# A change to a kernel

A Trainium2 kernel in raw Bass. Each change is traced through the code before it is run; then its result is given, and at the end why.

## The inputs

From the reference program:

~~~python
kernel_name = 'mk_conv_preact_d4_conv_nchw64_r2_ab813c'
~~~

The reference program's inputs, by name, type and shape:

~~~text
x: float32 [16, 32, 32, 32]
L0_conv_codebooks: float32 [8, 512, 32]
L1_conv_w_hidden: float32 [192, 32]
L1_conv_b_hidden: float32 [192]
L1_conv_w_dw: float32 [192, 3, 3]
L1_conv_b_dw: float32 [192]
L1_conv_w_proj: float32 [32, 64]
L1_conv_b_proj: float32 [32]
L1_conv_ln_w: float32 [64]
L1_conv_ln_b: float32 [64]
L2_conv_w_ud: float32 [32, 32, 9]
L2_conv_b_ud: float32 [32]
L2_conv_w_du: float32 [32, 32, 9]
L2_conv_b_du: float32 [32]
L2_conv_w_lr: float32 [32, 32, 9]
L2_conv_b_lr: float32 [32]
L2_conv_w_rl: float32 [32, 32, 9]
L2_conv_b_rl: float32 [32]
L3_conv_w_off: float32 [18, 32, 3, 3]
L3_conv_b_off: float32 [18]
L3_conv_g_gn_off: float32 [18]
L3_conv_b_gn_off: float32 [18]
L3_conv_w_dsc: float32 [32, 32, 9, 1]
L3_conv_b_dsc: float32 [32]
L3_conv_g_gn: float32 [32]
L3_conv_b_gn: float32 [32]
~~~

## The kernel

This version passes the check below. Parts that the changes do not touch are left out, as marked.

~~~python
from contextlib import ExitStack
import concourse.bass as bass
from concourse import mybir
F32 = mybir.dt.float32
BF16 = mybir.dt.bfloat16
F16 = mybir.dt.float16
U32 = mybir.dt.uint32
ALU = mybir.AluOpType
ACT = mybir.ActivationFunctionType
AX_X = mybir.AxisListType.X
P = 128
B, C, H, W = 16, 32, 32, 32
G = P // C
J = B // G
HW = H * W
BANK = 512
EPS = 1e-5
START = 1
NC, K = 8, 512
HALF = HW // 2
PAIRED = K // 2
CHUNKS = PAIRED // P
TT = HALF // P
TILES = TT * G
UNITS = 2 * J
ALL = UNITS * NC
PARTS = 3
GROUPS = (3, 3, 3, 3, 2, 2)
SLOTS = len(GROUPS)
FIRST = [sum(GROUPS[:k]) for k in range(SLOTS)]
END = [sum(GROUPS[:k + 1]) for k in range(SLOTS)]
WIDE = max(GROUPS)
MISC = 2 * WIDE
SPREAD, PICK = MISC, MISC + 1
# ... lines 35 to 37 left out
DRAIN = 5
LATE_HOTS = (G - 2 + G, G - 2 + G + 2 * G)
LOWEST = -3.0e38
# ... lines 41 to 46 stand in the diff
        def t(name, shape, dt=F32):
            return ctx.enter_context(nc.sbuf_tensor("l0_" + name, shape, dt))
        semaphores = []
        def sem(name):
            semaphores.append(ctx.enter_context(nc.semaphore("l0_" + name)))
            return semaphores[-1]
# ... lines 53 to 64 left out
        ct_slot = t("ct_slot", [P, 2, K])
# ... lines 66 to 72 left out
        top = t("top", [P, 2, TILES])
        idx8 = t("idx8", [P, 2, TILES, 8], U32)
        idx16 = t("idx16", [P, 2, TILES], F16)
# ... lines 76 to 102 left out
        s_gain = sem("gain")
        s_top = sem("top")
# ... lines 105 to 120 left out
        s_out = sem("out")
        s_later = sem("later_weights")
        s_alone = sem("alone")
# ... lines 124 to 129 stand in the diff
            v = w - n
            if isinstance(v, int) and not 0 <= v < ALL:
                return None
            return v, (i - n) % UNITS, par if i >= n else 1 - par
        def periods(period, drain):
            for w in range(ALL):
                stage, i = divmod(w, UNITS)
                period(w, i, True, stage % 2, (stage + 1) // 2 if stage else None)
            for i in range(drain):
                period(ALL + i, i, False, 0, None)
        block = ctx.enter_context(nc.Block())
        @block.sync
        def _(sp):
            def load_x(j):
                for g in range(G):
                    sp.dma_start(X[C * g:C * g + C, j * HW:(j + 1) * HW],
# ... lines 146 to 158 left out
            for name in L1_WEIGHTS:
                sp.dma_start(w1[name][:], io[name]).then_inc(s_later, 16)
# ... lines 161 to 165 left out
            for s in range(1, NC):
                if s >= 2:
                    sp.wait_ge(s_score, START + (s - 1) * (UNITS * TILES))
                sp.dma_start(ct_slot[:, s % 2, :], ct[:, s - 1, :]).then_inc(s_slot[s % 2], 16)
# ... lines 170 to 175 left out
            sp.wait_ge(s_later, START + 16 * len(L1_WEIGHTS))
# ... lines 177 to 179 left out
        def _(pe):
            pe.wait_ge(s_square, START + 2)
            pe.wait_ge(s_first, START + 16 * (1 + len(FIRST_CONSTS)))
            for a in range(2):
                mm = pe.matmul(ps[:, 0, :], csq_w[:, a, :], squares[:, a, :], start=(a == 0), stop=(a == 1))
            mm.then_inc(s_csqp, 1)
# ... lines 186 to 189 left out
            def scores(w, i, par, k):
# ... lines 191 to 193 left out
                if k >= 2:
                    pe.wait_ge(s_top, START + w * TILES + END[k - 2])
                elif not isinstance(w, int) or w > 0:
                    pe.wait_ge(s_top, START + w * TILES + (END[k + SLOTS - 2] - TILES))
                for n in range(FIRST[k], END[k]):
                    rows = slice(C * (n % G), C * (n % G) + C)
# ... lines 200 to 202 left out
                for n in range(FIRST[k], END[k]):
                    rows = slice(C * (n % G), C * (n % G) + C)
# ... lines 205 to 208 left out
            def spread(v, i, g):
# ... lines 210 to 215 left out
                for tt in range(TT):
                    n = G * tt + g
                    mm = pe.matmul(ps[:, SPREAD, P * tt:P * (tt + 1)],
                                   idx16[:, i % 2, n:n + 1].to_broadcast([P, P]), ident16[:],
                                   start=True, stop=True)
                mm.then_inc(s_ibp, 1)
            def pick(i, par, kind, c):
                for a in range(PARTS):
                    for g in range(G):
                        mm = pe.matmul(ps[C * g:C * g + C, PICK, :],
# ... lines 226 to 228 left out
                return mm
            def period(w, i, scoring, par, use):
# ... lines 231 to 233 left out
                for k in range(SLOTS):
                    if scoring:
                        scores(w, i, par, k)
                    if k == 0 and mid:
                        v, vi, vp = mid
                        if scoring or w == ALL:
                            pe.wait_ge(s_near, START + v * G + G)
                        else:
                            pe.wait_ge(s_near, START + (ALL - 2) * G + 2)
                            pe.wait_ge(s_last, START + LATE_HOTS[v - (ALL - 2)])
# ... lines 244 to 251 left out
                    if k == 1 and mid:
                        v, vi, vp = mid
                        if scoring or w == ALL:
# ... lines 255 to 267 left out
                    if k == 5 and late:
# ... lines 269 to 271 left out
                            pe.wait_ge(s_off, START + mid[0] + 1)
                        else:
                            pe.wait_ge(s_sign, START + v)
                        pe.matmul(ps[:, PICK, :], block_ones[:], product[:, vi % 2, :],
                                  start=True, stop=True).then_inc(s_side, 1)
            periods(period, DRAIN)
        @block.scalar
        def _(act):
            act.dma_start(csq_w[:], io["csq_w"]).then_inc(s_first, 16)
            for name in FIRST_CONSTS:
                act.dma_start(const[name][:], io[name]).then_inc(s_first, 16)
            for g in range(G):
                act.dma_start(ct_slot[C * g:C * g + C, 0, :], io["codes_t"][0]).then_inc(s_ct0, 16)
# ... lines 285 to 291 left out
            nc.scalar.copy(row_slot[:, 0, :], pick_csq[:, 0, :]).then_inc(s_row, 1)
            nc.scalar.copy(stage_row[:], pick_csq[:]).then_inc(s_row, 1)
            act.wait_ge(s_first, START + 16 * (1 + len(FIRST_CONSTS)))
            def deviation(n, js):
                act.wait_ge(s_gn[n], START + 3 * len(js))
                nc.scalar.activation(std[:, js.start:js.stop], mv[:, js.start:js.stop, 1], ACT.Sqrt,
# ... lines 298 to 307 left out
            def period(w, i, scoring, par, use):
                early, fresh, mid, late = (back(w, i, par, n) for n in (1, 2, 3, 4))
                if isinstance(w, int) and w == ALL + 2:
                    act.wait_ge(s_next, START + 3)
                    nc.scalar.activation(nstd[:, 0:1], nmv[:, 0:1, 1], ACT.Sqrt, bias=eps[:]).then_inc(s_next_std, 1)
                for k in range(SLOTS):
                    if scoring:
                        at = WIDE * (k % 2)
                        act.wait_ge(s_score, START + w * TILES + END[k])
                        nc.scalar.activation(gain[:, at:at + GROUPS[k], :], ps[:, at:at + GROUPS[k], PAIRED:],
                                             ACT.Relu).then_inc(s_gain, 1)
# ... lines 319 to 321 left out
                    if k == 1 and mid:
# ... lines 323 to 326 left out
                        nc.scalar.copy(step[:, vi % KEPT, :], ps[:, PICK, :]).then_inc(s_step, 1)
                    if k == 1 and early:
                        v, vi, vp = early
                        act.wait_ge(s_found, START + v * TILES + TILES)
                        nc.scalar.copy(idx16[:, vi % 2, :], idx8[:, vi % 2, :, 0]).then_inc(s_idx, 1)
                    if k >= 2 and early:
                        v, vi, vp = early
                        act.wait_ge(s_ibp, START + v * G + (k - 1))
                        nc.scalar.copy(ib16[:, vi % 2, k - 2, :], ps[:, SPREAD, :]).then_inc(s_ib, 1)
# ... lines 336 to 350 left out
        def _(pool):
# ... lines 352 to 373 left out
            for edge in (0, W + 1):
                nc.gpsimd.memset(xpad[:, :, 1:H + 1, edge:edge + 1], 0.0).then_inc(s_border, 1)
# ... lines 376 to 389 left out
            def period(w, i, scoring, par, use):
                early, fresh, mid, done = (back(w, i, par, n) for n in (1, 2, 3, 5))
                if done:
# ... lines 393 to 395 left out
                    nc.gpsimd.tensor_tensor(signed[:], signed[:], step[:, vi % KEPT, :],
                                            ALU.mult).then_inc(s_signed, 1)
# ... lines 398 to 417 left out
                if mid:
# ... lines 419 to 421 left out
                    nc.gpsimd.tensor_tensor(product[:, vi % 2, :], res[:, vi, :], step[:, vi % KEPT, :],
                                            ALU.mult).then_inc(s_product, 1)
# ... lines 424 to 429 stand in the diff
                dve.wait_ge(s_x[j], START + 16 * G)
                for h in range(2):
                    at = j * HW + h * HALF
                    nc.vector.bn_stats(stats[:, j, h, :], X[:, at:at + HALF]).then_inc(s_gn[n], 1)
            def gather(n, js):
                dve.wait_ge(s_gn[n], START + 2 * len(js))
                for j in js:
                    nc.vector.bn_aggr(mv[:, j, :], stats[:, j]).then_inc(s_gn[n], 1)
            def invert(n, js):
                dve.wait_ge(s_std, START + n + 1)
                nc.vector.reciprocal(rstd[:, js.start:js.stop], std[:, js.start:js.stop]).then_inc(s_gn[n], 1)
                dve.wait_ge(s_gn[n], START + 3 * len(js) + 1)
            def normalise(j):
                for h in range(2):
                    at = j * HW + h * HALF
                    nc.vector.tensor_scalar(res[:, 2 * j + h, :], X[:, at:at + HALF], mv[:, j, 0:1],
                                            rstd[:, j:j + 1], ALU.subtract, ALU.mult).then_inc(s_res, 1)
# ... lines 447 to 459 left out
            nc.vector.tensor_tensor(squares[:], squares[:], squares[:], ALU.mult).then_inc(s_square, 1)
# ... lines 461 to 464 left out
            nc.vector.tensor_tensor(ct_slot[:, 0, PAIRED:], ct_slot[:, 0, PAIRED:], ct_slot[:, 0, :PAIRED],
# ... lines 466 to 472 left out
            nc.vector.scalar_tensor_tensor(out=csq_left[:], in0=csq[:], scalar=const["part_mask"][:, 0:1],
                                           in1=ps[:, 0, :], op0=ALU.mult, op1=ALU.add).then_inc(s_csq, 1)
# ... lines 475 to 477 left out
            nc.vector.scalar_tensor_tensor(out=csq_left[:], in0=csq[:], scalar=const["part_mask"][:, 1:2],
                                           in1=csq_left[:], op0=ALU.mult, op1=ALU.add).then_inc(s_csq, 1)
# ... lines 480 to 487 left out
            def period(w, i, scoring, par, use):
                early, mid = (back(w, i, par, n) for n in (1, 3))
                for k in range(SLOTS):
                    if k == 0 and early:
                        dve.wait_ge(s_top, START + early[0] * TILES + TILES)
                        dve.sem_inc(s_alone, 1)
                    if k and scoring:
                        dve.wait_ge(s_top, START + w * TILES + END[k - 1])
# ... lines 496 to 525 left out
            def leave(i):
                dve.wait_ge(s_res, START + ALL + i + 1)
                xi = X[:, i * HALF:(i + 1) * HALF]
                nc.vector.tensor_tensor(xi, xi, res[:, i, :], ALU.subtract).then_inc(s_out, 1)
# ... lines 530 to 535 left out
            def next_image():
# ... lines 537 to 539 left out
                nc.vector.tensor_scalar(xpad[:, 0, 1:H + 1, 1:W + 1],
                                        X[:, 0:HW].rearrange("p (y x) -> p y x", x=W),
                                        nmv[:, 0, 0:1], nrstd[:, 0:1], ALU.subtract, ALU.mult).then_inc(s_next_x, 1)
            def drain(w, i, scoring, par, use):
# ... lines 544 to 546 left out
                if early:
                    dve.wait_ge(s_top, START + early[0] * TILES + TILES)
# ... lines 549 to 558 left out
                if i == 0:
                    for e in range(UNITS - DRAIN):
                        leave(e)
                if mid:
# ... lines 563 to 568 left out
                    nc.vector.tensor_tensor(product[:, vi % 2, :], res[:, vi, :], step[:, vi % KEPT, :],
                                            ALU.mult).then_inc(s_product, 1)
# ... lines 571 to 574 left out
                if done:
                    leave(done[1])
# ... lines 577 to 579 left out
PATCH = 8
PAIRS = H // PATCH
TOKT = HW // P
HID = 6 * C
QC = 2 * C
PADW = W + 2
TAPS_OF = ((0, 1, 2, 3), (4, 5, 6, 7))
REST = C + 4 * 3
CONV_BANKS = (0, 6)
OUT_BANK = 2
PIX = PATCH * PATCH
PRODS = 4 + 4 * (PIX - 4) // 2
L1_WEIGHTS = ("l1_wh", "l1_wd", "l1_fa", "l1_fb", "l1_fc", "l1_lnw", "l1_lnb", "l1_wp", "l1_bp")
def block_l1(nc, ps, X, io, const, w1, next1, next2):
    START = 0
    xpad, stats, mv, std, rstd = (next1[name] for name in ("xpad", "stats", "mv", "std", "rstd"))
    nstats, nmv, nstd, nrstd = (next2[name] for name in ("stats", "mv", "std", "rstd"))
    ident, eps = const["ident"], const["eps"]
    with ExitStack() as ctx:
        def t(name, shape, dt=F32):
            return ctx.enter_context(nc.sbuf_tensor("l1_" + name, shape, dt))
        semaphores = []
        def sem(name):
            semaphores.append(ctx.enter_context(nc.semaphore("l1_" + name)))
            return semaphores[-1]
        xt = t("xt", [P, 3, 3, HW])
# ... lines 606 to 612 stand in the diff
        msum = t("msum", [P, TOKT])
        mean = t("mean", [P, TOKT])
        cen = t("cen", [P, TOKT, QC])
        sq = t("sq", [P, TOKT, QC])
        vsum = t("vsum", [P, TOKT])
        pstd = t("pstd", [P, TOKT])
        prstd = t("prstd", [P, TOKT])
# ... lines 620 to 626 stand in the diff
        s_next_std = sem("next_std")
        s_next_xn = sem("next_xn")
        s_tail = sem("tail")
        s_std = sem("std")
        s_xn = sem("xn")
# ... lines 632 to 657 left out
            return INSIDE_LOADS + TAP_LOADS * (j + (g > 0))
        def lay_tap(copy, n, j):
            kx, ky = divmod(n, 3)
# ... lines 661 to 667 stand in the diff
                src = xpad[0:C, 0, ky:ky + H, kx:kx + W].rearrange("p (a r) (b c) -> p a b r c", r=PATCH, c=PATCH)
                if n < 8:
                    dst = xi[C * (n % 4):C * (n % 4) + C, n // 4, 0, :]
                    copy(dst.rearrange("p (a b r c) -> p a b r c", a=PAIRS, b=PAIRS, r=PATCH),
                         src).then_inc(s_direct[e], 1)
                else:
                    for u in range(2):
                        dst = xr[PIX * u:PIX * u + C, 0, :].rearrange("p (a b r c) -> p a b r c", a=PAIRS, b=PAIRS // 2,
                                                                      r=PATCH)
                        copy(dst, src[:, :, 2 * u:2 * u + 2]).then_inc(s_direct[e], 1)
        block = ctx.enter_context(nc.Block())
        @block.sync
        def _(sp):
# ... lines 681 to 683 left out
            def tap(g, n):
                kx, ky = divmod(n, 3)
                rows = slice(C * g, C * g + C)
                if n < 8:
                    sp.dma_start(xi[C * (n % 4):C * (n % 4) + C, n // 4, g, :],
                                 xt[rows, kx, ky, :]).then_inc(s_xi[g], 16)
                else:
                    halves = xt[rows, kx, ky, :].rearrange("p (a u t) -> p u a t", u=2, t=P)
# ... lines 692 to 710 left out
                    for n in range(9):
                        tap(g, n)
            for g in range(G):
# ... lines 714 to 726 stand in the diff
                    if done:
                        pe.wait_ge(s_qkv, START + done - 1 + py % 2)
                    for n in range(2):
                        for u in range(2):
                            at = P * (2 * py + u)
                            pe.matmul(ps[:, CONV_BANKS[py % 2] + u, 0:HID], xi[:, n, g, at:at + P], wc[:, n, :],
                                      start=(n == 0), stop=False)
                for py in (2 * pair, 2 * pair + 1):
                    for u in range(2):
                        rows = slice(PIX * u, PIX * u + REST)
                        mm = pe.matmul(ps[:, CONV_BANKS[py % 2] + u, 0:HID], xr[rows, g, P * py:P * (py + 1)],
                                       wc[rows, 2, :], start=False, stop=True)
                    mm.then_inc(s_conv, 1)
            def dft(g, j, first):
# ... lines 741 to 746 left out
                for m, at in ((fa, 0), (fb, QC)):
                    if at and (not first or g >= 2):
                        pe.wait_ge(s_yt, START + j * G + (g - 1))
                    for h in range(2):
                        rows = slice(PIX * h, PIX * (h + 1))
                        pe.matmul(ps[0:PRODS, 2 + 2 * h + (at > 0), :], m[rows, :],
                                  qkv[rows, g, :, at:at + QC], start=True, stop=True).then_inc(s_dft, 1)
            def inverse(g, j):
                pe.wait_ge(s_prod, START + j * (2 * G) + (2 * g + 2))
                for h in range(2):
                    mm = pe.matmul(ps[PIX * h:PIX * (h + 1), 4, :], fc[:], prod[:, h, :],
                                   start=True, stop=True)
                mm.then_inc(s_inv, 1)
            def turn(g, j, next_dft=True):
# ... lines 761 to 766 left out
                for py in range(PAIRS):
                    mm = pe.transpose(ps[:, 5, P * py:P * (py + 1)],
                                      y[3][:, 2 * py:2 * py + 2, :].rearrange("p t c -> p (t c)"), ident[:])
                mm.then_inc(s_tr, 1)
            def project(j):
                pe.wait_ge(s_yt, START + (j + 1) * G)
                for g in range(G):
                    for u in range(2):
                        rows = slice(QC * u, QC * (u + 1))
                        mm = pe.matmul(ps[C * g:C * g + C, OUT_BANK + u, :], wp[rows, :], yt[rows, g, :],
                                       start=True, stop=True, skip_group_check=True)
                mm.then_inc(s_proj, 1)
# ... lines 779 to 798 left out
        def _(act):
# ... lines 800 to 802 left out
            def copy_qkv(g, j, pairs):
                for py in pairs:
# ... lines 805 to 807 left out
                    nc.scalar.copy(qkv[:, g, 2 * py:2 * py + 2, :], ps[:, at:at + 2, 0:HID]).then_inc(s_qkv, 1)
            def copy_yt(g, j):
                act.wait_ge(s_tr, START + j * G + (g + 1))
                act.wait_ge(s_proj, START + j)
                nc.scalar.copy(yt[:, g, :], ps[:, 5, :]).then_inc(s_yt, 1)
# ... lines 813 to 822 left out
            for j in range(J):
                for g in range(G):
                    ahead = (g + 1, j) if g + 1 < G else (0, j + 1) if j + 1 < J else None
                    behind = (g - 1, j) if g else (G - 1, j - 1) if j else None
                    for h in range(2):
                        act.wait_ge(s_dft, START + j * (4 * G) + (4 * g + h + 1))
                        act.wait_ge(s_prod, START + j * (2 * G) + (max(0, 2 * g - 1 + h) if g else 0))
                        nc.scalar.copy(qf[:, h, :], ps[0:PRODS, 2 + 2 * h, :]).then_inc(s_qf, 1)
# ... lines 831 to 846 left out
                    if j + 1 < J:
# ... lines 848 to 851 left out
                        for n in range(3 * g, min(3 * g + 3, ACT_TAPS)):
                            lay_tap(nc.scalar.copy, n, j + 1).then_inc(s_xta, 1)
# ... lines 854 to 856 left out
        def _(pool):
            direct(nc.gpsimd.tensor_copy, "pool")
            pool.sem_inc(s_pool, 3 * G)
            for j in range(J):
                for g in range(G):
# ... lines 862 to 865 left out
                    nc.gpsimd.tensor_tensor(sq[:], cen[:], cen[:], ALU.mult).then_inc(s_pool, 1)
                    pool.wait_ge(s_ln, START + j * (G * LN_STEPS) + (g * LN_STEPS + 6))
                    nc.gpsimd.tensor_tensor(y[1][:], y[0][:], lnw[:, None, :].to_broadcast([P, TOKT, QC]),
                                            ALU.mult).then_inc(s_pool, 1)
                    pool.wait_ge(s_ln, START + j * (G * LN_STEPS) + (g * LN_STEPS + 7))
                    pool.wait_ge(s_tr, START + j * G + g)
                    nc.gpsimd.tensor_tensor(y[3][:], y[2][:], v, ALU.mult).then_inc(s_pool, 1)
# ... lines 873 to 879 stand in the diff
                for h in range(2):
                    at = j * HW + h * HALF
# ... lines 882 to 888 left out
            for j in range(1, J):
                nc.vector.tensor_scalar(xpad[:, j, 1:H + 1, 1:W + 1],
                                        X[:, j * HW:(j + 1) * HW].rearrange("p (y x) -> p y x", x=W),
                                        mv[:, j, 0:1], rstd[:, j:j + 1], ALU.subtract,
                                        ALU.mult).then_inc(s_xn, 1)
            dve.wait_ge(s_xn, START + J - 1)
            def add_output(j):
                xj = X[:, bass.ds(j * HW, HW)].rearrange("p (a r b c) -> p b a r c", r=PATCH, b=PAIRS, c=PATCH)
                for u in range(2):
                    dve.wait_ge(s_biased, START + j * 2 + (u + 1))
                    src = biased[:, u, :].rearrange("p (a x r c) -> p x a r c", x=2, r=PATCH, c=PATCH)
                    for x in range(2):
                        nc.vector.tensor_tensor(xj[:, 2 * u + x], xj[:, 2 * u + x], src[:, x],
                                                ALU.add).then_inc(s_out, 1)
            def next_moments(j):
                dve.wait_ge(s_out, START + PAIRS * (j + 1))
                for h in range(2):
                    at = j * HW + h * HALF
# ... lines 907 to 909 left out
            def next_image(j):
# ... lines 911 to 913 left out
                nc.vector.tensor_scalar(flat[:, j, 0:HW], X[:, j * HW:(j + 1) * HW], nmv[:, j, 0:1],
                                        nrstd[:, j:j + 1], ALU.subtract, ALU.mult).then_inc(s_next_xn, 1)
            flat = xpad.rearrange("p j y x -> p j (y x)")
            IMAGES = {(3, 2): 0, (0, 3): 1}
            for j in range(J):
                for g in range(G):
                    last = (g, j) == (G - 1, J - 1)
                    for h in range(2):
                        dve.wait_ge(s_dft, START + j * (4 * G) + (4 * g + h + 3))
                        dve.wait_ge(s_qf, START + j * (2 * G) + (2 * g + h + 1))
                        nc.vector.tensor_tensor(prod[:, h, :], qf[:, h, :], ps[0:PRODS, 3 + 2 * h, :],
                                                ALU.mult).then_inc(s_prod, 1)
# ... lines 926 to 932 left out
                    nc.vector.tensor_scalar(mean[:], msum[:], 1.0 / QC, None, ALU.mult).then_inc(s_ln, 1)
# ... lines 934 to 936 left out
                    if last:
                        dve.wait_ge(s_ln, START + j * (G * LN_STEPS) + (base + 3))
                        nc.vector.tensor_tensor(sq[:], cen[:], cen[:], ALU.mult).then_inc(s_tail, 1)
# ... lines 940 to 963 left out
                    if last:
                        dve.wait_ge(s_ln, START + j * (G * LN_STEPS) + (base + 7))
                        dve.wait_ge(s_tr, START + j * G + g)
                        nc.vector.tensor_tensor(y[3][:], y[2][:], qkv[:, g, :, 2 * QC:3 * QC],
                                                ALU.mult).then_inc(s_tail, 1)
# ... lines 969 to 979 left out
BLK = W // G
ROW = BLK + 2
SHIFTS = (-1, 0, 1)
STEPS = H - 1
# ... lines 984 to 990 left out
def block_l2(nc, ps, X, io, const, w3, ahead, s_xi, next2, xn):
    START = 0
    stats, mv, std, rstd = (next2[name] for name in ("stats", "mv", "std", "rstd"))
    last = J - 1
    ident, eps = const["ident"], const["eps"]
    xz, xi, xstats, xmv, xstd, xrstd = (ahead[name] for name in ("xz", "xi", "xstats", "xmv", "std", "rstd"))
    with ExitStack() as ctx:
        def t(name, shape, dt=F32):
            return ctx.enter_context(nc.sbuf_tensor("l2_" + name, shape, dt))
        def sem(name):
            return ctx.enter_context(nc.semaphore("l2_" + name))
        rows = t("rows", [P, H, B, ROW])
# ... lines 1003 to 1009 left out
        s_xn = sem("xn")
        s_later = sem("later_weights")
        s_zero = sem("zero")
        s_turned = sem("turned")
        s_left = {e: sem("left_" + e) for e in ("act", "dve")}
# ... lines 1015 to 1020 left out
        def line(d, n, shift=0):
            seq = rows if d < 2 else columns
            return seq[:, n, :, 1 + shift:1 + shift + BLK]
        def scan(d, step):
            for i in range(STEPS):
                step(d, i, (STEPS * d + i) % 2, STEPS * d + i)
        def current(d, i):
# ... lines 1028 to 1046 stand in the diff
        def _(sp):
            sp.dma_start(wt[:], io["l2_w"]).then_inc(s_in, 16)
            sp.dma_start(bias[:], io["l2_b"]).then_inc(s_in, 16)
            for name in L3_WEIGHTS:
                sp.dma_start(w3[name][:], io[name]).then_inc(s_later, 16)
            sp.wait_ge(s_in, START + 32)
            sp.wait_ge(s_later, START + 16 * len(L3_WEIGHTS))
            sp.wait_ge(s_zero, START + 1)
            sp.wait_ge(s_next_xz, START + 1)
            load_columns(sp, xz, xi, 0, range(0, 2), PIECES[0], s_xi[0])
        @block.gpsimd
        def _(pool):
# ... lines 1059 to 1065 stand in the diff
        def _(pe):
            def part(n):
# ... lines 1068 to 1083 stand in the diff
                z = [ps[m, parity, 0:P].rearrange("p (b x) -> p b x", b=B) for m in outs]
                pe.wait_ge(s_line, START + max(n, 1))
                for u in range(2):
                    pe.matmul(z[u], ident[:, outs[u]], line(d, current(d, i)), start=True, stop=False)
                pe.wait_ge(s_line, START + n + 1)
                for k, shift in enumerate(SHIFTS):
                    for u in range(2):
                        mm = pe.matmul(z[u], wt[:, d, k, outs[u]], line(d, previous(d, i), shift), start=False,
                                       stop=(k == len(SHIFTS) - 1))
                mm.then_inc(s_z, 1)
# ... lines 1094 to 1096 left out
            for half in range(2):
                for r in range(G):
                    for q in range(G):
                        at = 1 + BLK // 2 * half
# ... lines 1101 to 1107 stand in the diff
            for half in range(2):
                for g in range(G):
                    for r in range(G):
                        b = J * g + 2 * half
                        mm = move(2 * r + half, r, g, columns[part(r), :, b:b + 2, 1:1 + BLK].rearrange("p x j y -> p j y x"))
                mm.then_inc(s_turned, 1)
        @block.scalar
        def _(act):
# ... lines 1116 to 1124 stand in the diff
            load_columns(act, xz, xi, 0, range(2, G), PIECES[0], s_xi[1])
        @block.vector
        def _(dve):
            dve.sem_inc(s_line, 1)
            for h in range(2):
                at = last * HW + h * HALF
# ... lines 1131 to 1133 left out
            dve.wait_ge(s_std, START + 1)
            nc.vector.reciprocal(rstd[:, last:], std[:, last:]).then_inc(s_gn, 1)
            dve.wait_ge(s_gn, START + 4)
# ... lines 1137 to 1144 stand in the diff
                row = line(d, current(d, i))
# ... lines 1146 to 1162 stand in the diff
            for r in range(G):
                add_output(0, r)
            dve.wait_ge(s_out, START + G)
# ... lines 1166 to 1174 left out
            nc.vector.tensor_scalar(xz[:, 0, 1:H + 1, 1:W + 1], X[:, 0:HW].rearrange("p (y x) -> p y x", x=W),
                                    xmv[:, 0, 0:1], xrstd[:, 0:1], ALU.subtract, ALU.mult).then_inc(s_next_xz, 1)
# ... lines 1177 to 1190 left out
ROWS = H // 2
TERMS, SUMS, RAMPS, CUMS = 6, 6, 3, 2
SIDE, CUM, RAMP, ACC = 0, 1, 3, 6
PARTIALS = 2 * C
FIRST_OF = [next(n for n, it in enumerate(ITEMS) if it[0] == k) for k in POINTS]
LAST_OF = [max(n for n, it in enumerate(ITEMS) if it[0] == k) for k in POINTS]
RAMP_OF = {}
for _n, (_k, _m) in enumerate(ITEMS):
# ... lines 1199 to 1203 left out
SHIFTED = (H + 2) * PADW - 2
UPPER = (ROWS + 2) * PADW
PIECES = (slice(0, UPPER), slice(UPPER, SHIFTED))
# ... lines 1207 to 1209 left out
def block_l3(nc, ps, X, io, const, w3, ahead, s_xi, out):
    START = 0
    eps = const["eps"]
    xz, xi, xstats, xmv, std, rstd = (ahead[name] for name in ("xz", "xi", "xstats", "xmv", "std", "rstd"))
    with ExitStack() as ctx:
        def t(name, shape, dt=F32):
            return ctx.enter_context(nc.sbuf_tensor("l3_" + name, shape, dt))
        def sem(name):
            return ctx.enter_context(nc.semaphore("l3_" + name))
# ... lines 1219 to 1253 left out
        s_left = sem("left")
# ... lines 1255 to 1283 left out
        def _(pe):
# ... lines 1285 to 1289 left out
            def offset_conv(j, h, kys, bank=SIDE):
                for ky in kys:
# ... lines 1292 to 1296 left out
                    for g in range(G):
                        at = (ky + ROWS * h) * PADW
                        rows = xi[:, g, at:at + ROWS * PADW].rearrange("p (y x) -> p y x", x=PADW)
                        mm = pe.matmul(grid(ps[C * g:C * g + C, bank, :]), w_off[:, ky, :], rows[:, :, 0:W],
# ... lines 1301 to 1317 left out
            def accumulate(operands, first, last):
                for q, (k, values) in enumerate(operands):
                    for r in range(2):
                        rows = slice(PARTIALS * r, PARTIALS * (r + 1))
                        mm = pe.matmul(grid(ps[PARTIALS * q:PARTIALS * (q + 1), ACC + r, :]), w_dsc[rows, k, rows],
# ... lines 1323 to 1335 left out
            def join(p):
                pe.wait_ge(s_partial, START + 2 * p + 2)
                for r in range(2):
                    mm = pe.matmul(ps[PARTIALS * r:PARTIALS * (r + 1), SIDE, :], stack[:], partial[:, r, :],
# ... lines 1340 to 1409 left out
        def _(act):
# ... lines 1411 to 1414 left out
            def copy_raw(norm, j, h):
# ... lines 1416 to 1423 left out
                bank = ACC if norm == 0 and j == 0 and h == 1 else SIDE
# ... lines 1425 to 1527 left out
        def _(pool):
            a, b = MID, MID + W
            def extend(j):
                image = xe[:, j]
# ... lines 1532 to 1582 left out
        def _(dve):
# ... lines 1584 to 1640 left out
            for p in range(PASSES):
                j, h = divmod(p, 2)
                for n, (k, m) in enumerate(ITEMS):
# ... lines 1644 to 1648 left out
                    for e in range(2):
# ... lines 1650 to 1656 left out
                        dst = grid(term[:, q % TERMS, :])
# ... lines 1658 to 1723 left out
def lay_out(inputs, np):
# ... lines 1725 to 1738 left out
    part, stage = lane % C // NC, lane % NC
# ... lines 1740 to 1744 left out
    wh, wdw = np.asarray(inputs["L1_conv_w_hidden"]), np.asarray(inputs["L1_conv_w_dw"])
# ... lines 1746 to 1751 left out
    for n, taps in enumerate(TAPS_OF):
        a["l1_wh"][:, n] = np.tile(wh.T, (4, 1))
# ... lines 1754 to 1770 left out
    for d, n in enumerate(names):
        by_tap = np.asarray(inputs["L2_conv_w_" + n]).transpose(2, 1, 0)
        for k, shift in enumerate(SHIFTS):
# ... lines 1774 to 1800 left out
    for c, k in enumerate(POINTS):
# ... lines 1802 to 1805 left out
    at = np.arange(P)
# ... lines 1807 to 1812 left out
def build_program(nc, io, out):
    with ExitStack() as ctx:
        def t(name, shape, dt=F32):
            return ctx.enter_context(nc.sbuf_tensor(name, shape, dt))
        X = t("X", [P, J * HW])
        ps = ctx.enter_context(nc.psum_tensor("ps", [P, 8, BANK], F32))
        const = {name: t("c_" + name, list(io[name].shape), io[name].dtype) for name in CONSTS}
        moments = lambda name: {"stats": t(name + "_stats", [P, J, 2, 6]), "mv": t(name + "_mv", [P, J, 2]),
# ... lines 1821 to 1826 stand in the diff
            block_l0(nc, ps, X, io, const, w1, next1)
            block_l1(nc, ps, X, io, const, w1, next1, next2)
        w3 = {name: t("w_" + name, list(io[name].shape), F32) for name in L3_WEIGHTS}
        ahead = {"xz": t("l3_xz", [P, J, H + 2, PADW]), "xi": t("l3_xi", [3 * C, G, (H + 2) * PADW]),
# ... lines 1831 to 1833 left out
        block_l2(nc, ps, X, io, const, w3, ahead, s_xi, next2, next1["xpad"].rearrange("p j y x -> p j (y x)"))
        block_l3(nc, ps, X, io, const, w3, ahead, s_xi, out)
def kernel(**inputs):
# ... lines 1837 to 1843 left out
    out = nc.dram_tensor("out", (B, C, H, W), F32, kind="ExternalOutput").ap()
# ... lines 1845 to 1847 left out
~~~

## The check

Each version is built for the chip and then run in the instruction-level simulator with its race detector on. The run must end, and the outputs must be finite and agree with the reference within bounds. A version can fail by a data race, a semaphore race, a deadlock, NaN or inf, wrong values, a read of memory that it has not written, or a refusal by the build. The simulator fills memory that was never written with NaN and refuses most reads of bytes that still belong to an earlier tile.

## Change 1, to the kernel above

~~~diff
--- before.py
+++ after.py
@@ -41,6 +41,7 @@
 def block_l0(nc, ps, X, io, const, w1, next1):
     START = 0
     xpad, nstats, nmv, nstd, nrstd = (next1[name] for name in ("xpad", "stats", "mv", "std", "rstd"))
+    wc = next1["wc"]
     ident16, iota, eps = const["ident16"], const["iota"], const["eps"]
     minus_iota, one, block_ones = const["minus_iota"], const["one"], const["block_ones"]
     with ExitStack() as ctx:
@@ -124,6 +125,7 @@
         s_next = sem("next_stats")
         s_next_std = sem("next_std")
         s_next_x = sem("next_image")
+        s_wc = sem("combined_weights")
         s_border = sem("next_border")
         FARS = {e: [g for g in range(G) if FAR[g] == e] for e in sorted(set(FAR))}
         def back(w, i, par, n):
@@ -424,6 +426,9 @@
                 if early:
                     near(early[0], early[1], 1)
             periods(period, 0)
+            pool.wait_ge(s_later, START + 16 * len(L1_WEIGHTS))
+            nc.gpsimd.tensor_tensor(wc[:], w1["l1_wd"][:], w1["l1_wh"][:], ALU.mult).then_inc(s_wc, 1)
+            pool.wait_ge(s_wc, START + 1)
         @block.vector
         def _(dve):
             def measure(n, j):
@@ -606,7 +611,7 @@
         xi = t("xi", [P, 2, G, HW])
         xr = t("xr", [PIX + REST, G, HALF])
         wh, wd, fa, fb, fc, lnw, lnb, wp, bp = (w1[name] for name in L1_WEIGHTS)
-        wc = t("wc", [P, 3, HID])
+        wc = next1["wc"]
         qkv = t("qkv", [P, G, TOKT, HID])
         qf = t("qf", [PRODS, 2, BANK])
         prod = t("prod", [PRODS, 2, BANK])
@@ -620,7 +625,6 @@
         y = [t(f"y{i}", [P, TOKT, QC]) for i in range(4)]
         yt = t("yt", [P, G, BANK])
         biased = t("biased", [P, 2, BANK])
-        s_wc = sem("wc")
         s_gn = sem("gn_rest")
         s_direct = {e: sem("direct_" + e) for e in ("act", "dve", "pool")}
         s_next = sem("next_stats")
@@ -661,7 +665,7 @@
             image = xpad[:, bass.ds(j, 1), ky:ky + H, kx:kx + W].rearrange("p j y x -> p (j y) x")
             src = image.rearrange("p (a r) (b c) -> p a b r c", r=PATCH, c=PATCH)
             return copy(xt[:, kx, ky, :].rearrange("p (a b r c) -> p a b r c", a=PAIRS, b=PAIRS, r=PATCH), src)
-        DIRECT = {"act": (0, 1, 2), "dve": (3, 4, 5, 6, 8), "pool": (7,)}
+        DIRECT = {"act": (0, 1, 2, 3), "dve": (4, 5, 6, 8), "pool": (7,)}
         def direct(copy, e):
             for n in DIRECT[e]:
                 kx, ky = divmod(n, 3)
@@ -714,13 +718,12 @@
                 sp.wait_ge(s_xi[g], START + loads(g, J - 1))
         @block.tensor
         def _(pe):
-            pe.wait_ge(s_wc, START + 1)
             def conv(g, j, pair):
                 if pair == 0:
                     pe.wait_ge(s_xi[g], START + loads(g, j))
                     if g == 0 and j == 0:
-                        pe.wait_ge(s_direct["act"], START + 3)
-                        pe.wait_ge(s_direct["dve"], START + 6)
+                        pe.wait_ge(s_direct["act"], START + 4)
+                        pe.wait_ge(s_direct["dve"], START + 5)
                         pe.wait_ge(s_direct["pool"], START + 1)
                 done = (j * G + g) * PAIRS + 2 * pair
                 for py in (2 * pair, 2 * pair + 1):
@@ -873,7 +876,6 @@
         @block.vector
         def _(dve):
             direct(nc.vector.tensor_copy, "dve")
-            nc.vector.tensor_tensor(wc[:], wd[:], wh[:], ALU.mult).then_inc(s_wc, 1)
             for n in range(FIRST_ACT_TAPS, 9):
                 lay_tap(nc.vector.tensor_copy, n, 0).then_inc(s_xtd, 1)
             for j in range(1, J):
@@ -1028,19 +1030,24 @@
             return i + 1 if d % 2 == 0 else STEPS - 1 - i
         def previous(d, i):
             return i if d % 2 == 0 else STEPS - i
-        def bank(turn, n, half):
+        def bank(n, half):
             z = ps[:, 2 * n + half, :]
-            if turn == 0:
-                b = J * n + 2 * half
-                return z.rearrange("p (j y x) -> p j y x", j=2, y=H), \
-                    rows[:, :, b:b + 2, 1:1 + BLK].rearrange("p y j x -> p j y x")
             first = 4 * BLK // 2 * half + n
             return z.rearrange("p (x b y) -> p x b y", x=BLK // 2, b=B), \
                 columns[:, first:first + 4 * (BLK // 2 - 1) + 1:4, :, 1:1 + BLK]
+        FIRST_TURN = (slice(0, 2), slice(2, 3), slice(3, 4))
+        def leave_first(copy, e, piece, wait):
+            wait(s_turned, START + piece + 1)
+            js = FIRST_TURN[piece]
+            for n in ((0, 1) if e == "dve" else (2, 3)):
+                at = HALF // 2 * (js.start % 2)
+                z = ps[:, 2 * n + js.start // 2, at:at + HALF // 2 * (js.stop - js.start)]
+                copy(rows[:, :, J * n + js.start:J * n + js.stop, 1:1 + BLK].rearrange("p y j x -> p j y x"),
+                     z.rearrange("p (j y x) -> p j y x", y=H, x=BLK)).then_inc(s_left[e], 1)
         def leave(copy, e, turn, half, wait):
-            wait(s_turned, START + 2 * turn + half + 1)
+            wait(s_turned, START + 2 * turn + half + 2)
             for n in ((0, 1) if e == "dve" else (2, 3)):
-                src, dst = bank(turn, n, half)
+                src, dst = bank(n, half)
                 copy(dst, src).then_inc(s_left[e], 1)
         block = ctx.enter_context(nc.Block())
         @block.sync
@@ -1059,7 +1066,7 @@
             for seq in (rows, columns):
                 for edge in (0, ROW - 1):
                     nc.gpsimd.memset(seq[:, :, :, edge:edge + 1], 0.0).then_inc(s_border, 1)
-            pool.wait_ge(s_turned, START + 2)
+            pool.wait_ge(s_turned, START + 3)
             nc.gpsimd.memset(xz[:], 0.0).then_inc(s_zero, 1)
             pool.wait_ge(s_zero, START + 1)
         @block.tensor
@@ -1068,16 +1075,18 @@
                 return slice(C * n, C * n + C)
             def move(dst, n, q, moving):
                 return pe.matmul(ps[part(q), dst, :], ident[part(n), part(n)], moving, start=True, stop=True)
-            for half in range(2):
-                if half:
+            for piece, js in enumerate(FIRST_TURN):
+                if piece == 2:
                     pe.wait_ge(s_xn, START + 1)
                 for q in range(G):
                     for g in range(G):
-                        image = xn[part(g), 2 * half:2 * half + 2, 0:HW].rearrange("p j (y x q) -> p q j y x", q=G, x=BLK)
-                        mm = move(2 * g + half, g, q, image[:, q])
+                        image = xn[part(g), js, 0:HW].rearrange("p j (y x q) -> p q j y x", q=G, x=BLK)
+                        half, at = js.start // 2, HALF // 2 * (js.start % 2)
+                        mm = pe.matmul(ps[part(q), 2 * g + half, at:at + HALF // 2 * (js.stop - js.start)],
+                                       ident[part(g), part(g)], image[:, q], start=True, stop=True)
                 mm.then_inc(s_turned, 1)
             for e in s_left:
-                pe.wait_ge(s_left[e], START + 4)
+                pe.wait_ge(s_left[e], START + 6)
             pe.wait_ge(s_in, START + 32)
             def step(d, i, parity, n):
                 outs = [slice(m, m + P // 2) for m in (0, P // 2)]
@@ -1101,7 +1110,7 @@
                         mm = move(2 * q + half, q, r, rows[part(q), r::4, :, at:at + BLK // 2].rearrange("p y b x -> p x b y"))
                 mm.then_inc(s_turned, 1)
             for e in s_left:
-                pe.wait_ge(s_left[e], START + 8)
+                pe.wait_ge(s_left[e], START + 10)
             for d in range(2, DIRS):
                 scan(d, step)
             pe.wait_ge(s_line, START + DIRS * STEPS + 1)
@@ -1116,9 +1125,10 @@
             act.wait_ge(s_gn, START + 3)
             nc.scalar.activation(std[:, last:], mv[:, last:, 1], ACT.Sqrt, bias=eps[:]).then_inc(s_std, 1)
             act.wait_ge(s_border, START + 4)
-            for turn in range(2):
-                for half in range(2):
-                    leave(nc.scalar.copy, "act", turn, half, act.wait_ge)
+            for piece in range(3):
+                leave_first(nc.scalar.copy, "act", piece, act.wait_ge)
+            for half in range(2):
+                leave(nc.scalar.copy, "act", 1, half, act.wait_ge)
             act.wait_ge(s_next, START + 3)
             nc.scalar.activation(xstd[:, 0:1], xmv[:, 0:1, 1], ACT.Sqrt, bias=eps[:]).then_inc(s_next_std, 1)
             act.wait_ge(s_next_xz, START + 1)
@@ -1137,8 +1147,8 @@
             nc.vector.tensor_scalar(xn[:, last, 0:HW], X[:, last * HW:], mv[:, last, 0:1], rstd[:, last:],
                                     ALU.subtract, ALU.mult).then_inc(s_xn, 1)
             dve.wait_ge(s_border, START + 4)
-            for half in range(2):
-                leave(nc.vector.tensor_copy, "dve", 0, half, dve.wait_ge)
+            for piece in range(3):
+                leave_first(nc.vector.tensor_copy, "dve", piece, dve.wait_ge)
             def step(d, i, parity, n):
                 dve.wait_ge(s_z, START + n + 1)
                 z = ps[:, parity, 0:P].rearrange("p (b x) -> p b x", b=B)
@@ -1146,17 +1156,17 @@
                 nc.vector.scalar_tensor_tensor(out=row, in0=z, scalar=bias[:, d:d + 1], in1=row,
                                                op0=ALU.add, op1=ALU.max).then_inc(s_line, 1)
             for e in s_left:
-                dve.wait_ge(s_left[e], START + 4)
+                dve.wait_ge(s_left[e], START + 6)
             for d in range(2):
                 scan(d, step)
             for half in range(2):
                 leave(nc.vector.tensor_copy, "dve", 1, half, dve.wait_ge)
             for e in s_left:
-                dve.wait_ge(s_left[e], START + 8)
+                dve.wait_ge(s_left[e], START + 10)
             for d in range(2, DIRS):
                 scan(d, step)
             def add_output(half, r):
-                dve.wait_ge(s_turned, START + 4 + half + 1)
+                dve.wait_ge(s_turned, START + 5 + half + 1)
                 xj = X[:, HW * 2 * half:HW * (2 * half + 2)].rearrange("p (j y r x) -> p r j y x", j=2, r=G, x=W)
                 z = ps[:, 2 * r + half, :].rearrange("p (j y x) -> p j y x", j=2, x=W)
                 nc.vector.tensor_tensor(xj[:, r], xj[:, r], z, ALU.add).then_inc(s_out, 1)
@@ -1821,6 +1831,7 @@
                                 "std": t(name + "_std", [P, J]), "rstd": t(name + "_rstd", [P, J])}
         next1, next2 = moments("l1"), moments("l2")
         next1["xpad"] = t("l1_xpad", [P, J, H + 2, PADW])
+        next1["wc"] = t("l1_wc", [P, 3, HID])
         with ExitStack() as early:
             w1 = {name: early.enter_context(nc.sbuf_tensor("w_" + name, list(io[name].shape), F32))
                   for name in L1_WEIGHTS}
~~~

### Trace

1. The hunks in the diff's order.
 - block_l0: `wc = next1["wc"]` and a new semaphore `s_wc`. At the end of Pool's stream come a wait on `s_later`, a `tensor_tensor` of `l1_wd` and `l1_wh` into `wc`, and a wait on `s_wc`.
 - block_l1: `wc` is taken from `next1`; the local `s_wc`, PE's wait on it and the Vector product are gone.
 - block_l1: tap 3 moves from "dve" to "act" in `DIRECT`, and PE's waits become 4 and 5.
 - block_l2: `bank` loses its turn 0. `FIRST_TURN` cuts the four images into (0,1), (2), (3), with `leave_first` for the copies. Counts on `s_turned` and `s_left` move.
 - build_program: `next1["wc"]` is allocated as [P, 3, HID] before block_l0.

2. `wc` on Pool. The operands are SBUF tensors, which GpSimd may read and write; PSUM is not involved. Who writes `l1_wd` and `l1_wh`? The sync queue: `sp.dma_start(w1[name][:], io[name]).then_inc(s_later, 16)`, nine names, 144 in all. Pool waits for `START + 16 * len(L1_WEIGHTS)`, which is 144. Only the full total meets that, so partial DMA counts cannot mislead it. The local START is 0, as `START = 0` stands at the head of block_l0.

3. Does anything use `wc` too early? Its only printed reader is `conv` in block_l1. Pool ends block_l0 with `pool.wait_ge(s_wc, START + 1)`, so the write has landed before Pool leaves that block. Other data crosses the same boundary: `direct` reads `xpad`, written in block_l0, with no printed semaphore of block_l1 before it. The boundary itself is not printed in detail, but Pool's explicit completion wait leaves nothing of `wc` in flight there. `l1_wc` has been moved, not duplicated, so no name clashes.

4. Space. `wc` takes 3 * 192 * 4 = 2304 bytes per partition. It moves from the scope of block_l1 to the outer one, so the other blocks gain 2304 bytes. Their totals cannot be formed from the printed lines, and the growth is small.

5. `DIRECT`. "act" has four taps, all below 8, with one increment each: 4. "dve" has 4, 5 and 6 with one each and tap 8 with two: 5. "pool" has 1. PE's waits are 4, 5 and 1, so they match. Tap 3 writes `xi[96:128, 0, 0, :]` from `xpad[0:32]`, a distinct 32-partition slice. Could `next_image(0)` on Vector overwrite `xpad` while ScalarE reads it? It happens at (g, j) = (3, 2), behind waits on `s_dft`, whose matmuls follow `conv`, and PE's first `conv` waits for act's 4. That closes it.

6. Counts in block_l2. The first turn increments `s_turned` three times, the second gives 4 and 5, the third 6 and 7. `leave` with turn 1 waits for 2 + half + 2, which is 4 and 5. `add_output` waits for 5 + half + 1, which is 6 and 7. Pool waits for 3, after every first-turn read of `xn`. For `s_left`, three pieces of two copies give 6 per engine, and two halves of two copies raise it to 10. The waits read 6 and 10. No stale 4 or 8 remains in the printed lines.

7. Shapes. One image gives 32 * 8 = 256 elements per q, and `HALF // 2` is 256. Piece 0: js 0:2, half 0, at 0, 512 columns of bank 2g. Piece 1: js 2:3, half 1, at 0, 256 columns of bank 2g + 1. Piece 2: js 3:4, half 1, at 256, columns 256 to 511 of bank 2g + 1. `leave_first` computes the same places: `2 * n + js.start // 2` and at = 0, 0, 256. The destinations `J * n + js` cover all four images per n.

8. Is piece 1's image available? Image 2 is now read before PE's wait on `s_xn`. Block_l2 writes only `xn[:, last, 0:HW]` with last = 3, and `s_xn` counts only that write. Images below 3 come from block_l1's `next_image`; the calls past `IMAGES` are in omitted lines. In block_l2 nothing printed touches image 2, so the new read adds no hazard there.

9. Does `start=True` of piece 2 damage piece 1 in the same bank? The Trainium skill's PSUM page says that such a matmul clears has-written bits over the bank and quadrant, but not data. Each output is a single complete matmul and nothing accumulates, so columns 0 to 255 survive.

10. What orders piece 2's matmuls against the copies of piece 1? Both use banks 1, 3, 5 and 7, on all quadrants. PE's only gate is `if piece == 2: pe.wait_ge(s_xn, START + 1)`. It has no wait on `s_left` until 6, after all three pieces. The readers of piece 1 wait for `s_turned` at 2, which PE raises just before it goes on to piece 2. In the old code piece 0 used even banks and the second half odd banks, so a copy never shared a bank with a running matmul.

11. Could program order close that by accident? Vector emits `s_xn` before any `leave_first`, so PE's gate can open before Vector has copied anything. When `s_turned` is 2, Vector copies n = 0, 1 from banks 1 and 3, and ScalarE n = 2, 3 from banks 5 and 7, columns 0 to 255. At that moment PE is free to write columns 256 to 511 of all four banks: q runs over the quadrants and g over banks 1, 3, 5 and 7. With s_xn early, the copies and the writes overlap. If s_xn comes late, Vector's copies of piece 0 and piece 1 still follow it in Vector's queue while PE's piece 2 starts on it. No wait separates them on any schedule.

12. Are disjoint columns enough? The Trainium skill's PSUM page says no: two different engines on one bank and quadrant at once raise a collision, disjoint columns included, and readers mostly get wrong data. It asks for ordering by bank and quadrant, not by address. The bytes themselves are disjoint, so a byte-only comparison would not object; the check's race class does name bank conflicts.

13. Weighing. The `wc` move, the tap counts, the `s_turned` and `s_left` sums and the PSUM columns all agree. The fault is the shared odd bank: PE writes the second 256 columns while ScalarE and Vector read the first 256 with no ordering edge. It is met in the first turn of block_l2. The forecast is a race through a PSUM bank conflict, with doubt only over whether the overlap is judged by bank.

Verdict before the run: it fails with a data race (chance of passing: 30 in 100).

### Result

The version failed with a data race.

~~~text
PsumBankConflict: PSUM bank conflict (core 0): Activation READ(ps) and the earlier PE WRITE(ps) both use PSUM bank 5, partitions 0-31, and nothing orders them: the earlier instruction is PE instruction #6821 and engine Activation is only synchronized with PE instructions through #6818.
Prior Instruction I-17437 :  PE Matmult out=[dt.float32@ps_set+2816:[[4096, 32], [1, 256]]] in=[dt.float32@l1_xpad_set+299404:[[4624, 32], [4, 256]], dt.float32@c_ident_set+8256:[[128, 32], [1, 32]]] start_tensor_calc=True stop_tensor_calc=True tile_size=(32, 32) tile_position=(64, 0) 
Current Instruction I-18771 : ACT TensorCopy wait:S[l2_turned]>=2 out=[dt.float32@l2_rows_set+101:[[5120, 128], [160, 32], [1, 8]]] in=[dt.float32@ps_set+2560:[[4096, 128], [1, 256]]]  update:S[l2_left_act]++1
~~~

## Trying a fix

Steps 10 to 12 found this fault. PE #6821 writes image 3 for g = 2, q = 0 at ps_set+2816, bank 5 column 256; ScalarE's piece 1 copy reads from +2560, column 0. #6818, the last synchronized PE instruction, fits the end of piece 1.

~~~diff
--- before.py
+++ after.py
@@ -1079,4 +1079,6 @@
                 if piece == 2:
                     pe.wait_ge(s_xn, START + 1)
+                    for e in s_left:
+                        pe.wait_ge(s_left[e], START + 4)
                 for q in range(G):
                     for g in range(G):
~~~

Pieces 0 and 1 give two increments each per engine, so a count of 4 means that both engines have left the odd banks. The last two come only after s_turned reaches 3, so 4 is unambiguous. No cycle forms, because the copies of piece 1 need only s_turned at 2. No space is added. What remains is a fault behind the first one, such as the write of image 2 in omitted lines, which weighs little. Chance of passing: 91 in 100.

The patched version passed the check.

The run confirms that the wait for four increments per engine removes the reported race without a deadlock or a later fault; the patched version was not run on a chip. It cures the fault and keeps the three pieces. It gives up overlap of piece 2's matmuls with the copies of pieces 0 and 1. "need only s_turned at 2" is too narrow: ScalarE also waits for `s_gn` and `s_border`, Vector for `s_gn`, `s_std` and `s_border`.

## Why change 1 failed

The checker wants accesses by two engines to one PSUM bank ordered, and the Trainium skill's PSUM page gives the same rule: two engines may not touch one bank and quadrant at once, even in disjoint columns. Before the change, each half filled whole banks, even ones first and odd ones second, so a copy waited for its bank's last write.

A chip could be harmed whenever the two accesses overlap in time: the page says that hardware does not stall, raises `PSUM_COLLISION`, and colliding readers mostly get wrong data.

The trace in hindsight. The forecast before the first run was right, and steps 10 to 12 decided it. One clause of step 12 proves false: it says that the check's race class names bank conflicts, but the check as printed names only a data race and a semaphore race. Only the result's message names a bank conflict as what the check reports.

The result settles the doubt in step 13: the overlap is judged by bank. Step 11's Vector copies are the same hazard in banks 1 and 3. The message names only ScalarE in bank 5, so that pair was not run to a report; the patched version orders both engines' copies.

The recounts hold: nine weights give 144, `wc` takes 2304 bytes, each piece of one image fills 256 columns, `s_turned` reaches 7 and `s_left` 10. Steps 5 and 8 rest partly on left-out lines: part of the body of `next_image` and its calls.

To carry over. When a change splits one PSUM bank's fill into pieces with separate signals, check that the engine copying an early piece is ordered against the matmuls still writing that bank in the same 32-partition quadrants, because disjoint columns do not separate them.
